# A change to a kernel

A Trainium2 kernel in Tile for eight cores. Each change is traced through the code before it is run; then its result is given, and at the end why.

## The inputs

The reference program's inputs, by name, type and shape, before any split over the cores:

~~~text
x: bfloat16 [4, 32, 32, 16]
L0_conv_M: bfloat16 [32, 32, 1, 32, 32, 1]
L0_conv_Wp: bfloat16 [32, 32, 1, 32, 32, 1]
L0_conv_G: bfloat16 [32, 32, 3, 3, 16, 16]
L1_conv_M: bfloat16 [32, 32, 1, 32, 32, 1]
L1_conv_Wp: bfloat16 [32, 32, 1, 32, 32, 1]
L1_conv_G: bfloat16 [32, 32, 3, 3, 16, 16]
L2_conv_M: bfloat16 [32, 32, 1, 32, 32, 1]
L2_conv_Wp: bfloat16 [32, 32, 1, 32, 32, 1]
L2_conv_G: bfloat16 [32, 32, 3, 3, 16, 16]
L3_conv_h0: bfloat16 [16, 16, 1, 1]
L3_conv_numerators: bfloat16 [4, 16, 16, 8, 8]
L3_conv_denumerator: bfloat16 [16, 16, 8, 8]
~~~

## The kernel

This version passes the check below.

~~~python
import numpy as np
import ml_dtypes
import concourse.bass as bass
import concourse.tile as tile
from concourse import mybir
BF = mybir.dt.bfloat16
F32 = mybir.dt.float32
ALU = mybir.AluOpType
AF = mybir.ActivationFunctionType
AX = mybir.AxisListType
ET = mybir.EngineType
EPS = 1e-5
CORES = ("core_a", "core_b", "hbm")
N_STAGES = 12
OFFS = (0, 1, 2, 3)
def input_shard_spec():
    spec = {}
    for l in range(3):
        spec[f"L{l}_conv_M"] = (CORES, None, None, None, None, None)
        spec[f"L{l}_conv_Wp"] = (CORES, None, None, None, None, None)
        spec[f"L{l}_conv_G"] = (CORES, None, None, None, None, None)
    spec["L3_conv_h0"] = (None, CORES, None, None)
    spec["L3_conv_numerators"] = (None, None, CORES, None, None)
    spec["L3_conv_denumerator"] = (None, CORES, None, None)
    return spec
def _tables():
    bf = ml_dtypes.bfloat16
    p = np.arange(128)
    t = {}
    t["ident"] = np.eye(128, dtype=np.float32).astype(bf)
    slot = np.where(p % 32 < 16, p % 32, 0)
    dm = (slot[:, None] == np.arange(16)[None, :]).astype(np.float32)
    jf = np.concatenate(
        [p[:, None] // 16 == np.arange(8)[None, :], -1.0 * (p[:, None] % 16 == np.arange(16)[None, :])],
        axis=1).astype(np.float32)
    tt, c = (p // 16) % 2, p % 16
    gm = np.zeros((128, 2, 2, 8), np.float32)
    gm[p, 0, tt, c // 2] = 1.0
    gm[p, 1, tt, c // 2] = -1.0
    t["pack"] = np.concatenate(
        [gm.reshape(128, 32), dm, jf, np.stack([tt, 1 - tt], axis=1)], axis=1).astype(np.float32)
    same = (c[:, None] // 2 == c[None, :] // 2)
    t["gsum"] = (same / 2048.0).astype(np.float32)
    neg = np.zeros((4, 16, 32, 16), np.float32)
    for k in range(16):
        neg[:, k, :, k] = -1.0
    t["negi"] = neg.reshape(4, 16, 512).astype(bf)
    t["neg1"] = np.broadcast_to(-np.eye(16, dtype=np.float32).reshape(1, 256), (128, 256)).astype(bf)
    k1, k2 = np.meshgrid(np.arange(32), np.arange(17), indexing="ij")
    k1, k2 = k1.ravel().astype(np.float64), k2.ravel().astype(np.float64)
    tw = np.zeros((65, 2, 640), np.float64)
    w0 = 2 * np.pi / 32
    for s in range(8):
        for u in range(8):
            ph = w0 * (k1 * (s + 1) + k2 * (u + 1))
            tw[s * 8 + u, 0, :544] = np.cos(ph)
            tw[s * 8 + u, 1, :544] = -np.sin(ph)
    for s, u in [(0, j) for j in range(9)] + [(j, 0) for j in range(1, 9)]:
        ph = w0 * (k1 * s + k2 * u)
        tw[64, 0, :544] += np.cos(ph)
        tw[64, 1, :544] += -np.sin(ph)
    tw[64, 0, 544:] = 1.0
    tw = tw.reshape(65, 1280)
    hi = tw.astype(bf)
    t["tw"] = np.stack([hi, (tw - hi.astype(np.float64)).astype(bf)], axis=1).reshape(65, 2560)
    wk = np.where((k2 == 0) | (k2 == 16), 1.0, 2.0) / 1024.0
    s, u = np.meshgrid(np.arange(32), np.arange(32), indexing="ij")
    s, u = s.ravel(), u.ravel()
    ph = w0 * (k1[:, None] * s[None, :] + k2[:, None] * u[None, :])
    ic = np.zeros((2, 640, 1024), np.float64)
    ic[0, :544] = wk[:, None] * np.cos(ph)
    ic[1, :544] = -wk[:, None] * np.sin(ph)
    t["ic"] = ic.reshape(2, 5, 128, 1024).transpose(2, 1, 0, 3).reshape(128, 10240).astype(np.float32).astype(bf)
    u4, v = p // 32, p % 32
    sh = np.zeros((128, 2, 4, 34), np.float32)
    sh[p, 0, u4, v + 1] = 1.0
    sh[p, 1, u4, v] = 1.0
    t["shift"] = sh.reshape(128, 272).astype(bf)
    sel = np.zeros((128, 8, 4, 4), np.float32)
    sel[p, v % 8, u4, v // 8] = 1.0
    t["sel"] = sel.reshape(128, 128).astype(bf)
    ri = np.zeros((8, 128, 4, 4, 32), np.float32)
    v8, i = p // 16, p % 16
    for r in range(8):
        for vb in range(4):
            for q in range(128):
                if i[q] // 2 == r:
                    ri[r, q, vb, i[q] % 2, vb * 8 + v8[q]] = 1.0
    t["ri"] = ri.reshape(8, 128, 512).astype(bf)
    return t
def kernel(tc, ins, outs):
    nc = tc.nc
    out = outs[0]
    tabs = {k: nc.inline_tensor(v, name=f"tab_{k}") for k, v in _tables().items()}
    hp = nc.dram_tensor("h_pad", [16, 2, 32, 64], BF)
    from contextlib import ExitStack
    with ExitStack() as es:
        ctx = es.enter_context
        cst = ctx(tc.sbuf_pool(name="cst", bufs=1))
        wk = ctx(tc.sbuf_pool(name="wk", bufs=2))
        dpool = ctx(tc.sbuf_pool(name="dpool", bufs=3))
        img = ctx(tc.sbuf_pool(name="img", bufs=2))
        psc = ctx(tc.psum_pool(name="psc", bufs=1))
        clk = {"pe": 0.0, "a": 0.0, "d": 0.0}
        freed = [0.0] * 8
        held = set()
        def bank(shape, dt, keep=None):
            i = min((i for i in range(8) if i not in held), key=lambda i: freed[i])
            if keep is not None:
                held.add(i)
                slot_of[keep] = i
            clk["pe"] = max(clk["pe"], freed[i])
            freed[i] = max(clk.values()) + 700
            slot_of["new"] = i
            return psc.tile(shape, dt, name=f"cv{i}")
        slot_of = {}
        def const(name, shape, dt, src, eng):
            tl = cst.tile(shape, dt, name=name)
            eng.dma_start(out=tl[:], in_=src)
            return tl
        X = [[cst.tile([128, 8, 16], BF, name=f"x_{l}_{b}") for b in range(4)] for l in range(3)]
        XO = [[cst.tile([128, 16], BF, name=f"xo_{l}_{b}") for b in range(4)] for l in range(3)]
        XT = [[cst.tile([128, 8, 136], BF, name=f"xt_{l}_{b}") if l or b else None for b in range(4)] for l in range(3)]
        RX = [cst.tile([128, 8, 16], BF, name=f"rx_{b}") for b in range(4)]
        YL = cst.tile([64, 8, 32], BF, name="yl")
        x = ins["x"]
        def load_x(b, eng):
            eng.dma_start(out=X[0][b][:], in_=x[b].rearrange("(k u) v c -> (u v) k c", u=4))
        G = [cst.tile([128, 5, 512], BF, name=f"g_{l}") for l in range(3)]
        taps = {0: (1, 2), 1: (4, 5), 2: (7, 8), 3: (0, 6), 4: (3, 9)}
        def load_g(l, r):
            src = ins[f"L{l}_conv_G"].rearrange("r j h w c f -> r (h w c) j f")
            def go(out, in_):
                nc.sync.dma_start(out=out, in_=in_)
            lo = 32 * r
            dst = G[l][lo:lo + 32].rearrange("p k (j f) -> p k j f", f=16)
            for k in range(3):
                go(dst[:, k], src[r, 48 * k:48 * k + 32])
            go(G[l][lo:lo + 16, 3, :], tabs["negi"][r])
            go(dst[16:32, 3], src[r, 80:96])
            go(dst[0:16, 4], src[r, 32:48])
            go(dst[16:32, 4], src[r, 128:144])
        ones = cst.tile([128, 128], BF, name="ones")
        nc.vector.memset(ones[:], 1.0 / 2048)
        eps = cst.tile([128, 1], F32, name="eps")
        nc.vector.memset(eps[:], EPS)
        warm = cst.tile([128, 1], F32, name="warm")
        load_x(0, nc.sync)
        ident = const("ident", [128, 128], BF, tabs["ident"][:, :], nc.scalar)
        gnat = cst.tile([128, 10, 16, 16], BF, name="gnat")
        nc.sync.dma_start(
            out=gnat[:, 1:10].rearrange("p t c f -> p (t c f)"), in_=ins["L0_conv_G"].rearrange("r j h w c f -> (r j) (h w c f)"))
        nc.scalar.activation(warm[:], eps[:], AF.Sqrt)
        apid = nc.scalar.partition_id()
        for b in (1, 2, 3, 0):
            nc.scalar.dma_start(
                out=XO[0][b][:], in_=x[b, bass.ds(apid * 4, 4)].rearrange("u v c -> (u v) c"))
        HS = {}
        HS["shift"] = const("shift", [128, 2, 136], BF, tabs["shift"][:, :].rearrange("p (h f) -> p h f", h=2), nc.scalar)
        pack = const("pack", [128, 74], F32, tabs["pack"][:, :], nc.sync)
        gmask = pack[:, 0:32].rearrange("p (a h g) -> p a h g", a=2, h=2)
        dmask, jf, edge = pack[:, 32:48], pack[:, 48:72], pack[:, 72:74]
        nc.sync.dma_start(out=gnat[:, 0].rearrange("p c f -> p (c f)"), in_=tabs["neg1"][:, :])
        load_x(1, nc.sync)
        WN, MN, WT, MT, RS = {}, {}, {}, {}, {}
        WB = {}
        def load_wb(l, r, g):
            if l not in WB:
                WB[l] = wk.tile([128, 4, 2, 1024], BF, name="wb")
            src = ins[f"L{l}_conv_Wp"].rearrange("i j a p q b -> i j (a p q b)")[r, 16 + 8 * g:24 + 8 * g]
            nc.sync.dma_start(out=WB[l][:, r, g, :], in_=src.unsqueeze(1).to_broadcast([8, 16, 1024]))
        for r in (0, 2, 1, 3):
            load_wb(0, r, 0)
        def load_wm(l, eng):
            MN[l] = wk.tile([128, 1024], BF, name="mnat")
            WN[l] = wk.tile([128, 1024], BF, name="wnat")
            eng.dma_start(out=MN[l][:], in_=ins[f"L{l}_conv_M"].rearrange("i j a p q b -> (i j) (a p q b)"))
            eng.dma_start(out=WN[l][:], in_=ins[f"L{l}_conv_Wp"].rearrange("i j a p q b -> (i j) (a p q b)"))
        load_x(2, nc.sync)
        for r in (0, 2, 1, 3):
            load_wb(0, r, 1)
        load_x(3, nc.sync)
        load_wm(0, nc.sync)
        pid = nc.sync.partition_id()
        XW2 = [cst.tile([128, 288], BF, name=f"xw_{i}") for i in range(4)]
        for i in (1, 2, 3, 0):
            nc.gpsimd.memset(XW2[i][:], 0.0)
        half = cst.tile([128, 8], F32, name="half")
        nc.gpsimd.memset(half[:], -0.5)
        one1 = cst.tile([128, 1], BF, name="one1")
        nc.gpsimd.memset(one1[:], 1.0)
        Q = [cst.tile([128, 34, 34], BF, name=f"q_{h}") for h in range(2)]
        for q in Q:
            nc.vector.memset(q[:], 0.0)
        A = [[cst.tile([128, 34, 32], BF, name=f"a_{i}_{w}") for w in range(2)] for i in range(2)]
        WZ = [cst.tile([128, 8, 4, 32], BF, name=f"wz_{i}") for i in range(2)]
        FZ = [cst.tile([128, 4, 96], F32, name=f"fz_{i}") for i in range(2)]
        def zeros_early():
            for z in A[1] + A[0][1:]:
                nc.gpsimd.memset(z[:, 0:34:33], 0.0)
        SP = {}
        AD, IMG, R, D, ACC, ST, XD, F = {}, {}, {}, {}, {}, {}, {}, {}
        def use(eng, ns):
            k = "a" if eng is nc.scalar else "d" if eng is nc.vector else None
            if k:
                clk[k] = max(clk[k], clk["pe"]) + ns
        XZ = []
        def zeros_late(n):
            if n == 0:
                for z in WZ + FZ:
                    nc.gpsimd.memset(z[:], 0.0)
                return
            for b in range(4):
                if not b:
                    HS["hs"] = cst.tile([128, 8, 64], BF, name="hs")
                    nc.gpsimd.memset(HS["hs"][:], 0.0)
                z = cst.tile([128, 240], BF, name=f"xz_{b}")
                nc.gpsimd.memset(z[:], 0.0)
                XZ.append(z)
        def gturn(k):
            dst = G[0][:, k].bitcast(F32).rearrange("p (j f) -> p f j", f=8)
            t0, t1 = taps[k]
            src = gnat[:].rearrange("p t c f -> p (t c f)").bitcast(F32).rearrange(
                "p (t c f) -> p f t c", c=16, f=8)[:, :, t0:t1 + 1:t1 - t0, :]
            nc.vector.transpose(dst, src)
        def warm_pe(n):
            junk = bank([128, 512], F32)
            for _ in range(n):
                nc.tensor.matmul(junk[:, 0:128], ones[:], ones[:], start=True, stop=True)
        def turn(l, which):
            nat = (MN if which == "m" else WN)[l]
            ps = bank([128, 8, 128], BF)
            for k in range(8):
                nc.tensor.transpose(ps[:, k, :], nat[:, 128 * k:128 * k + 128], ident[:])
            if which == "m":
                tl = wk.tile([128, 8, 128], BF, name="mt")
                MT[l] = tl
                nc.scalar.copy(tl[:], ps[:])
                use(nc.scalar, 1000)
                freed[slot_of["new"]] = clk["a"] + 100
            else:
                WT[l] = WZ[l % 2]
                nc.vector.tensor_copy(
                    WT[l][:, :, :, 0:16], ps[:].rearrange("p k (r j) -> p k r j", r=4)[:, :, :, 0:16])
                use(nc.vector, 400)
                freed[slot_of["new"]] = clk["d"] + 100
        def rowsum(l):
            ps = bank([128, 1], F32)
            for k in range(8):
                nc.tensor.matmul(ps[:], MT[l][:, k, :], one1[:], start=(k == 0), stop=(k == 7))
            RS[l] = wk.tile([128, 1], F32, name="rs")
            nc.scalar.copy(RS[l][:], ps[:])
        def square(l, b, eng):
            x2 = wk.tile([128, 128], BF, name="x2")
            xf = X[l][b][:].rearrange("p k c -> p (k c)")
            eng.tensor_tensor(out=x2[:], in0=xf, in1=xf, op=ALU.mult)
            ST[l, b] = [x2]
            use(eng, 400)
        def moments(l, b):
            x2 = ST[l, b][0]
            xf = X[l][b][:].rearrange("p k c -> p (k c)")
            ps = bank([128, 2, 128], F32)
            clk["pe"] += 300
            nc.tensor.matmul(ps[:, 0, :], ones[:], xf, start=True, stop=True)
            nc.tensor.matmul(ps[:, 1, :], ones[:], x2[:], start=True, stop=True)
            me = wk.tile([128, 2, 8], F32, name="me")
            nc.vector.tensor_reduce(
                out=me[:], in_=ps[:].rearrange("p q (k g e) -> p q g k e", k=8, g=8), axis=AX.XY, op=ALU.add)
            ST[l, b].append(me)
            use(nc.vector, 330)
            freed[slot_of["new"]] = clk["d"] + 100
        def variance(l, b, eng):
            me = ST[l, b][1]
            va = wk.tile([128, 8], F32, name="va")
            eng.tensor_tensor(out=va[:], in0=me[:, 0], in1=me[:, 0], op=ALU.mult)
            eng.tensor_tensor(out=va[:], in0=me[:, 1], in1=va[:], op=ALU.subtract)
            eng.tensor_scalar(out=va[:], in0=va[:], scalar1=0.0, scalar2=EPS, op0=ALU.max, op1=ALU.add)
            ST[l, b].append(va)
        def affine(l, b, eng):
            _, me, va = ST[l, b]
            ad = cst.tile([128, 2, 8], F32, name=f"ad_{l}_{b}")
            if eng is nc.vector:
                sq = wk.tile([128, 8], F32, name="sq")
                nc.scalar.activation(sq[:], va[:], AF.Sqrt)
                eng.reciprocal(ad[:, 0], sq[:])
            else:
                eng.tensor_tensor(out=ad[:, 0], in0=va[:], in1=half[:], op=ALU.pow)
            eng.tensor_tensor(out=ad[:, 1], in0=me[:, 0], in1=ad[:, 0], op=ALU.mult)
            AD[l, b] = ad
            pr = wk.tile([128, 2, 2, 8], F32, name="pr")
            eng.tensor_tensor(
                out=pr[:], in0=ad[:].unsqueeze(2).to_broadcast([128, 2, 2, 8]),
                in1=gmask, op=ALU.mult)
            ST[l, b].append(pr)
        def columns(l, b):
            pr = ST[l, b][3]
            sd = wk.tile([128, 4], F32, name="sd")
            if l or b:
                src, dst = pr[:].rearrange("p a h g -> p a (h g)"), sd[:, 0:2]
            else:
                src, dst = pr[:].rearrange("p a h g -> p (a h) g"), sd[:]
            nc.vector.tensor_reduce(out=dst, in_=src, axis=AX.X, op=ALU.add)
            ST[l, b].append(sd)
            use(nc.vector, 100)
        def widen(l, b, eng):
            xd = wk.tile([128, 8, 8, 16], BF, name="xd", bufs=1)
            eng.tensor_copy(xd[:], X[l][b][:].unsqueeze(2).to_broadcast([128, 8, 8, 16]))
            XD[l, b] = xd
            use(eng, 335)
        def planes(l, b, rows=((0, 32),)):
            sd = ST[l, b][4]
            pss = []
            for i in range(2):
                xd = XD[l, b]
                ps = bank([128, 32, 32], BF)
                for k in range(8):
                    nc.tensor.transpose(
                        ps[:, 4 * k:4 * k + 4, :].rearrange("p u v -> p (u v)"),
                        xd[:, k].rearrange("p a c -> p (a c)"), ident[:])
                pss.append(ps)
            mine = slot_of["new"]
            q0, q1 = Q
            clk["pe"] += 700
            IMG[l, b] = [None] * 3
            for lo, hi in rows:
                nc.vector.tensor_scalar(
                    out=q1[:, 1 + lo:1 + hi, 1:33], in0=pss[0][:, lo:hi], scalar1=sd[:, 1:2], scalar2=sd[:, 3:4],
                    op0=ALU.mult, op1=ALU.add)
                use(nc.vector, 720)
                nc.scalar.activation(
                    q0[:, 1 + lo:1 + hi, 1:33], pss[-1][:, lo:hi], AF.Identity, bias=sd[:, 2:3], scale=sd[:, 0:1])
                clk["a"] = max(clk["a"], clk["d"])
                use(nc.scalar, 1100)
                freed[mine] = clk["a"] + 100
                yield
        def plane_of(l, b):
            sd = ST[l, b][4]
            pair = A[b % 2]
            src = XT[l][b][:].rearrange("p r (u v) -> p (r u) v", v=34)
            nc.vector.tensor_scalar(
                out=pair[0][:, 1:33], in0=src[:, :, 0:32], scalar1=sd[:, 0:1], scalar2=sd[:, 1:2],
                op0=ALU.mult, op1=ALU.add)
            use(nc.vector, 600)
            nc.scalar.activation(
                pair[1][:, 1:33], src[:, :, 1:33], AF.Identity, bias=sd[:, 1:2], scale=sd[:, 0:1])
            use(nc.scalar, 1000)
            for w in range(2):
                side = pair[w][:, 1:33, 31 * w]
                nc.gpsimd.tensor_scalar(
                    out=side, in0=side, scalar1=edge[:, w:w + 1], scalar2=None, op0=ALU.mult)
            IMG[l, b] = pair + [None]
            down(l, b)
        def down(l, b):
            t = img.tile([128, 32, 32], BF, name="ib")
            src = A[b % 2][1]
            for r in range(4):
                for h in range(2):
                    lo = 32 * r + 16 * h
                    nc.sync.dma_start(
                        out=t[lo:lo + 16], in_=src[32 * r + 16:32 * r + 32, 2 * h:2 * h + 32])
            IMG[l, b][2] = t
        def taps_of(l, b, n, eng, lo=0, hi=34):
            q0, q1 = Q
            hi = min(hi, 32 if n else 34)
            IMG[l, b][0:2] = A[b % 2]
            if n == 0:
                t, in0, in1 = A[b % 2][0], q0[:, :, 0:32], q1[:, :, 1:33]
            elif n == 1:
                t, in0, in1 = A[b % 2][1][:, 1:33], q0[:, 1:33, 1:33], q1[:, 1:33, 2:34]
            else:
                if lo == 0:
                    IMG[l, b][2] = img.tile([128, 32, 32], BF, name="ib")
                t, in0, in1 = IMG[l, b][2], q0[:, 0:32, 2:34], q1[:, 2:34, 2:34]
            eng.tensor_tensor(out=t[:, lo:hi], in0=in0[:, lo:hi], in1=in1[:, lo:hi], op=ALU.add)
            use(eng, 20 * (hi - lo))
        def first(l, bs):
            n = len(bs)
            ps = bank([128, n, 16], F32)
            clk["pe"] += 200 * n
            for i, b in enumerate(bs):
                for k in range(8):
                    nc.tensor.matmul(ps[:, i], MT[l][:, k, :], X[l][b][:, k, :], start=(k == 0), stop=(k == 7))
            f = wk.tile([128, n, 8, 2], F32, name=f"f{n}", bufs=2)
            nc.scalar.copy(f[:].rearrange("p n g e -> p n (g e)"), ps[:])
            use(nc.scalar, 100)
            for i, b in enumerate(bs):
                F[l, b] = f[:, i]
        def first_end(l, b):
            f, ad = F[l, b], AD[l, b]
            sh = [128, 8, 2]
            nc.gpsimd.tensor_tensor(out=f, in0=f, in1=ad[:, 0].unsqueeze(2).to_broadcast(sh), op=ALU.mult)
            t = wk.tile([128, 8], F32, name="ft")
            nc.gpsimd.tensor_scalar(out=t[:], in0=ad[:, 1], scalar1=RS[l][:], scalar2=None, op0=ALU.mult)
            nc.gpsimd.tensor_tensor(out=f, in0=f, in1=t[:].unsqueeze(2).to_broadcast(sh), op=ALU.subtract)
            r = cst.tile([128, 16], F32, name=f"r_{l}_{b}")
            nc.gpsimd.tensor_tensor(out=r[:], in0=f.rearrange("p g e -> p (g e)"), in1=XO[l][b][:], op=ALU.add)
            R[l, b] = r
        def wpart(l, b, ks):
            if 0 in ks:
                ACC[l, b] = bank([128, 16, 16], F32, "acc")
            acc = ACC[l, b][:].rearrange("p j f -> p (j f)")
            for k in ks:
                if k == 7:
                    for g in range(2):
                        for r in range(4):
                            nc.tensor.matmul(
                                acc[32 * r:32 * r + 32, 0:16], FZ[b % 2][:, r, 32 * g:32 * g + 32], jf[:, 8:24],
                                start=False, stop=False, tile_position=(0, 32 * r))
                for r in range(4):
                    nc.tensor.matmul(
                        acc[32 * r:32 * r + 32, :], WT[l][:, k, r, :],
                        D[l, b, k // 4][:, r, 256 * (k % 4):256 * (k % 4) + 256],
                        start=(k == 0), stop=(k == 7), tile_position=(0, 32 * r))
            clk["pe"] += 131 * len(ks) + 330
        def fuse(l, b, eng):
            sp = SP[l, b]
            ss = wk.tile([128, 4, 2], F32, name="ss")
            eng.tensor_tensor(out=ss[:], in0=sp[:, :, :, 0], in1=sp[:, :, :, 1], op=ALU.add)
            fz = FZ[b % 2][:, :, 16:96].rearrange("p r (g s) -> p r g s", s=40)[:, :, :, 0:8]
            sh = [128, 4, 2, 8]
            eng.tensor_tensor(
                out=fz, in0=ss[:].unsqueeze(3).to_broadcast(sh),
                in1=jf[:, 0:8].unsqueeze(1).unsqueeze(1).to_broadcast(sh), op=ALU.mult)
        def wend(l, b, fast):
            acc = ACC[l, b]
            xn = XO[l + 1][b][:] if l < 2 else XZ[b][:, 112:128]
            pr = wk.tile([128, 16, 16], F32, name="prod")
            mask = dmask.unsqueeze(2).to_broadcast([128, 16, 16])
            if fast:
                nc.vector.tensor_tensor(out=pr[:], in0=acc[:], in1=mask, op=ALU.mult)
                sec = wk.tile([128, 16], F32, name="sec")
                nc.vector.tensor_reduce(out=sec[:], in_=pr[:].rearrange("p j f -> p f j"), axis=AX.X, op=ALU.add)
                nc.vector.tensor_tensor(out=xn, in0=R[l, b][:], in1=sec[:], op=ALU.subtract)
            else:
                nc.scalar.copy(pr[:], acc[:])
                use(nc.scalar, 290)
                tt = nc.gpsimd.tensor_tensor
                tt(out=pr[:], in0=pr[:], in1=mask, op=ALU.mult)
                for n in (8, 4, 2, 1):
                    tt(out=pr[:, 0:n], in0=pr[:, 0:n], in1=pr[:, n:2 * n], op=ALU.add)
                tt(out=xn, in0=R[l, b][:], in1=pr[:, 0], op=ALU.subtract)
            held.discard(slot_of["acc"])
            freed[slot_of["acc"]] = max(clk["pe"], clk["a"])
            if l < 2:
                share(X[l + 1][b], xn, sems[4 * l + b])
                widen_own(l + 1, b)
        def widen_own(l, b):
            nc.gpsimd.tensor_copy(
                XW2[b][:].rearrange("p (h q) -> p h q", h=2)[:, :, 0:128].rearrange(
                    "p h (r k) -> p h r k", k=32)[:, :, :, 0:16],
                XO[l][b][:].unsqueeze(1).unsqueeze(1).to_broadcast([128, 2, 4, 16]))
        def turn_own(l, b):
            ps = bank([128, 136], F32)
            for h in range(2):
                nc.tensor.matmul(ps[:], XW2[b][:, 128 * h:128 * h + 128], HS["shift"][:, h], start=(h == 0), stop=(h == 1))
            xt = wk.tile([128, 136], BF, name="xto")
            nc.scalar.copy(xt[:], ps[:])
            use(nc.scalar, 250)
            share(XT[l][b], xt[:], sems[13 + 4 * l + b])
        def share(dst, src, sem, pat="R p f -> S p R f"):
            inc = cc.remote_dma_broadcast_einops(dst[:], src, remote_sem=sem, repeat=pat)
            cc.wait_inc(sem, inc, acquire=[dst[:]])
        def filt_load():
            HS["tw"] = const("tw", [65, 2, 2, 640], BF, tabs["tw"][:, :].rearrange("p (h a f) -> p h a f", h=2, a=2), nc.sync)
            HS["ic"] = cst.tile([128, 5, 2, 1024], BF, name="big")
            HS["sel"] = const("sel", [128, 8, 16], BF, tabs["sel"][:, :].rearrange("p (a f) -> p a f", a=8), nc.sync)
            HS["gsum"] = const("gsum", [128, 128], F32, tabs["gsum"][:, :], nc.sync)
            HS["ri"] = const(
                "ri", [128, 4, 128], BF, tabs["ri"][bass.ds(pid, 1)].rearrange("o p (a f) -> p (o a) f", a=4), nc.sync)
            nat = cst.tile([64, 64], BF, name="tapnat")
            nc.sync.dma_start(out=nat[0:32], in_=ins["L3_conv_denumerator"].rearrange("i j s t -> (i j) (s t)"))
            nc.sync.dma_start(out=nat[32:64], in_=ins["L3_conv_numerators"][0].rearrange("i j s t -> (i j) (s t)"))
            h0 = cst.tile([32, 1], BF, name="h0")
            nc.sync.dma_start(out=h0[:], in_=ins["L3_conv_h0"].rearrange("i j a b -> (i j) (a b)"))
            HS["nat"], HS["h0"] = nat, h0
        def filt_ic(q):
            nc.sync.dma_start(
                out=HS["ic"][:, q].rearrange("p a f -> p (a f)"), in_=tabs["ic"][:, 2048 * q:2048 * q + 2048])
        def filt_spec():
            tp = cst.tile([65, 64], BF, name="taps")
            nc.gpsimd.memset(tp[64:65, 0:32], 1.0)
            nc.gpsimd.memset(tp[64:65, 32:64], 0.0)
            ps = bank([64, 64], BF)
            nc.tensor.transpose(ps[:], HS["nat"][:], ident[0:64, 0:64])
            nc.scalar.copy(tp[0:64, :], ps[:])
            HS["tp"] = tp
        def filt_freq():
            tp = HS["tp"]
            sp = cst.tile([128, 5, 2, 64], F32, name="spec")
            for lo, hi in ((0, 4), (4, 5)):
                ps = bank([128, hi - lo, 2, 64], F32)
                for q in range(lo, hi):
                    for a in range(2):
                        for h in range(2):
                            nc.tensor.matmul(ps[:, q - lo, a, :], HS["tw"][:, h, a, 128 * q:128 * q + 128], tp[:],
                                             start=(h == 0), stop=(h == 1))
                nc.scalar.copy(sp[:, lo:hi], ps[:])
            ar, br = sp[:, :, 0, 0:32], sp[:, :, 0, 32:64]
            ai, bi = sp[:, :, 1, 0:32], sp[:, :, 1, 32:64]
            t = [cst.tile([128, 5, 32], F32, name=f"ht{i}") for i in range(4)]
            hh = cst.tile([128, 5, 2, 32], BF, name="hh")
            HS["hh"], HS["t"] = hh, t
            HS["ops"] = [
                (t[0][:], ar, ar, ALU.mult), (t[1][:], ai, ai, ALU.mult), (t[0][:], t[0][:], t[1][:], ALU.add),
                (t[1][:], br, ar, ALU.mult), (t[2][:], bi, ai, ALU.mult), (t[1][:], t[1][:], t[2][:], ALU.add),
                (hh[:, :, 0, :], t[1][:], t[0][:], ALU.mult),
                (t[2][:], bi, ar, ALU.mult), (t[3][:], br, ai, ALU.mult), (t[2][:], t[2][:], t[3][:], ALU.subtract),
                (hh[:, :, 1, :], t[2][:], t[0][:], ALU.mult)]
        def filt_ops(lo, hi):
            for dst, a, b, op in HS["ops"][lo:hi]:
                nc.gpsimd.tensor_tensor(out=dst, in0=a, in1=b, op=op)
        def filt_rec(q):
            t = HS["t"]
            nc.vector.reciprocal(t[0][:, q], t[0][:, q])
            use(nc.vector, 220)
        def filt_taps():
            ps = bank([128, 256], F32)
            n = 0
            for q in range(5):
                for a in range(2):
                    for g in range(4):
                        nc.tensor.matmul(
                            ps[32 * g:32 * g + 32, :], HS["hh"][:, q, a, :], HS["ic"][:, q, a, 256 * g:256 * g + 256],
                            start=(n == 0), stop=(n == 9), tile_position=(0, 32 * g))
                    n += 1
            hs = HS["hs"]
            nc.scalar.copy(hs[:, :, 32:64], ps[:].rearrange("p (u v) -> p u v", v=32))
            nc.vector.tensor_scalar(
                out=hs[0:32, 0, 32:33], in0=ps[0:32, 0:1], scalar1=HS["h0"][:], scalar2=None, op0=ALU.add)
            for g in range(4):
                nc.sync.dma_start(
                    out=hp[:, :, 8 * g:8 * g + 8, :].rearrange("i j u m -> (i j) u m"), in_=hs[32 * g:32 * g + 32])
            pw = cst.tile([128, 64, 56], BF, name="pw")
            for v8 in range(8):
                nc.sync.dma_start(
                    out=pw[16 * v8:16 * v8 + 16],
                    in_=hp[:, :, :, 8 - v8:64 - v8].rearrange("i j u m -> i (j u) m"))
            HS["pw"] = pw
        def filt_blocks(vb):
            if vb == 0:
                HS["p4"] = cst.tile([128, 4, 32, 2, 32], BF, name="big")
                HS["n3"] = cst.tile([128, 4, 4, 32], BF, name="n3")
            nc.gpsimd.tensor_copy(
                HS["p4"][:, vb].rearrange("p u j t -> p j u t"),
                HS["pw"][:, :, 24 - 8 * vb:56 - 8 * vb].rearrange("p (j u) t -> p j u t", j=2))
        def spread(b):
            ps = bank([128, 16], F32)
            for rho in range(8):
                nc.tensor.matmul(
                    ps[:], XZ[b][:, 112 - 16 * rho:240 - 16 * rho], HS["sel"][:, rho, :],
                    start=(rho == 0), stop=(rho == 7))
            xs = cst.tile([128, 16], BF, name=f"xs_{b}")
            nc.scalar.copy(xs[:], ps[:])
            use(nc.scalar, 200)
            share(RX[b], xs[:], sems[8 + b])
        def sums(b):
            s3 = cst.tile([128, 2], F32, name=f"s3_{b}")
            xf = RX[b][:].rearrange("p r f -> p (r f)")
            junk = wk.tile([128, 128], BF, name="junk")
            nc.scalar.activation(junk[:], xf, AF.Square, accum_out=s3[:, 1:2])
            nc.vector.tensor_reduce(out=s3[:, 0:1], in_=xf, axis=AX.X, op=ALU.add)
            use(nc.scalar, 400)
            use(nc.vector, 200)
            HS["s3", b] = s3
        def group(b, eng):
            ps = bank([128, 2], F32)
            nc.tensor.matmul(ps[:], HS["gsum"][:], HS["s3", b][:], start=True, stop=True)
            me = cst.tile([128, 2], F32, name=f"me3_{b}")
            if eng is nc.vector:
                eng.tensor_copy(me[:], ps[:])
            else:
                nc.scalar.copy(me[:], ps[:])
            va = cst.tile([128, 3], F32, name=f"va3_{b}")
            if eng is nc.vector:
                nc.scalar.activation(va[:, 1:2], ps[:, 1:2], AF.Identity, bias=eps[:])
            eng.tensor_scalar(
                out=va[:, 0:1], in0=me[:, 0:1], scalar1=me[:, 0:1], scalar2=me[:, 1:2], op0=ALU.mult, op1=ALU.min)
            if eng is nc.vector:
                sq = cst.tile([128, 1], F32, name=f"sq3_{b}")
                nc.scalar.activation(sq[:], va[:, 0:1], AF.Sqrt, bias=va[:, 1:2], scale=-1.0)
                eng.reciprocal(va[:, 2:3], sq[:])
                use(nc.scalar, 200)
            else:
                eng.tensor_scalar(
                    out=va[:, 1:2], in0=me[:, 1:2], scalar1=va[:, 0:1], scalar2=EPS, op0=ALU.subtract, op1=ALU.add)
                eng.tensor_tensor(out=va[:, 2:3], in0=va[:, 1:2], in1=half[:, 0:1], op=ALU.pow)
            HS["g3", b] = (me, va)
            use(eng, 300)
        def norm(b, eng):
            me, va = HS["g3", b]
            src = RX[b][:].rearrange("p r (u w) -> p w (r u)", w=4)
            eng.tensor_scalar(
                out=HS["n3"][:, :, b, :], in0=src, scalar1=me[:, 0:1], scalar2=va[:, 2:3],
                op0=ALU.subtract, op1=ALU.mult)
            use(eng, 400)
        def last(lo, hi, sem, parts=(16,)):
            nb = hi - lo
            y = bank([128, nb, 32], F32, f"y{lo}")
            for w in range(4):
                for b in range(lo, hi):
                    nc.tensor.matmul(
                        y[:, b - lo, :], HS["ri"][:, w, :], RX[b][:].rearrange("p r (u w) -> p w (r u)", w=4)[:, w],
                        start=(w == 0 and b == lo), stop=False)
            m = 0
            for top in parts:
                while m < top:
                    for w in range(4):
                        nc.tensor.matmul(
                            y[:, :, 2 * m:32], HS["p4"][:, w, 2 * m:2 * m + 2].rearrange("p d j t -> p (d j t)"),
                            HS["n3"][:, w, lo:hi, 0:32 - 2 * m], start=False, stop=(m == 15 and w == 3))
                    m += 1
                yield
            yh = cst.tile([64, nb, 33], F32, name=f"yh_{lo}")
            nc.gpsimd.memset(yh[:], 0.0)
            nc.scalar.copy(yh[:, :, 1:33], y[64:128])
            ys = cst.tile([64, nb, 32], BF, name=f"ys_{lo}")
            nc.vector.tensor_tensor(out=ys[:], in0=y[0:64], in1=yh[:, :, 0:32], op=ALU.add)
            if nb == 1:
                dst, src, pat = YL, ys[:, 0, :], "R p f -> S p R f"
            else:
                dst, src, pat = YA3, ys[:], "R p b f -> S p R b f"
            share(dst, src, sem, pat)
        def store(b):
            o = wk.tile([32, 32, 8, 2], BF, name="osb", bufs=4)
            for h in range(2):
                z = bank([32, 4, 64], BF)
                for r in range(4):
                    src = YL[:, 4 * h + r, :] if b == 3 else YA3[:, 4 * h + r, b, :]
                    nc.tensor.transpose(z[:, r, :], src, ident[0:64, 0:64])
                dst, src = o[:, :, 4 * h:4 * h + 4, :], z[:].rearrange("s r (j t) -> s t r j", j=2)
                if h:
                    nc.scalar.copy(dst, src)
                else:
                    nc.vector.tensor_copy(dst, src)
            nc.sync.dma_start(out=out[b].rearrange("s t c -> s (t c)"), in_=o[:].rearrange("s t r j -> s (t r j)"))
        YA3 = cst.tile([64, 8, 3, 32], BF, name="ya3")
        bufs_in = [X[l][b][:] for l in range(1, 3) for b in range(4)] + [XT[l][b][:] for l in range(3) for b in range(4) if l or b] + [RX[b][:] for b in range(4)] + [YA3[:], YL[:]]
        with tc.collective(replica_groups=[list(range(8))], shared_outs=bufs_in, sems=25) as cc:
            with tc.manual_schedule(engines={ET.PE, ET.Activation, ET.DVE, ET.Pool, ET.SP}):
                sems = list(cc.sems)
                vec, pool = nc.vector, nc.gpsimd
                warm_pe(14)
                square(0, 0, vec)
                widen(0, 0, vec)
                moments(0, 0)
                warm_pe(12)
                variance(0, 0, vec)
                affine(0, 0, vec)
                columns(0, 0)
                pl = planes(0, 0, ((0, 18), (18, 32)))
                next(pl)
                gturn(0)
                warm_pe(18)
                for b in (1, 2, 3):
                    widen_own(0, b)
                square(0, 1, pool)
                gturn(1)
                taps_of(0, 0, 0, vec, 0, 19)
                gturn(2)
                gturn(3)
                taps_of(0, 0, 1, vec, 0, 18)
                gturn(4)
                taps_of(0, 0, 2, pool, 0, 17)
                list(pl)
                for n, lo in ((0, 19), (1, 18), (2, 17)):
                    taps_of(0, 0, n, pool, lo, 34)
                square(0, 2, pool)
                zeros_early()
                clk["d"] = 3000
                hooks = {}
                def at(st, chunk, fn, *a):
                    hooks.setdefault(8 * st + chunk, []).append((fn, a))
                for st in range(N_STAGES):
                    l, b = divmod(st, 4)
                    l2, b2 = divmod(st + 2, 4)
                    l1, b1 = divmod(st + 1, 4)
                    l0, b0 = divmod(st - 1, 4)
                    c1 = 2 if st else 5
                    if l2 < 3 and st:
                        at(st, 1, square, l2, b2, pool)
                    if st:
                        at(st, c1, fuse, l0, b0, vec)
                    if l1 < 3:
                        at(st, c1, plane_of, l1, b1)
                    if st % 4 == 2 and l < 2:
                        at(st, 0, turn, l + 1, "m")
                    if st % 4 == 2 and l < 2:
                        at(st, c1, rowsum, l + 1)
                    if st % 4 == 0 and st:
                        at(st, c1, turn, l, "w")
                    if st == 1:
                        at(st, c1, rowsum, 0)
                    if st == 8:
                        at(st, c1, filt_taps)
                    if st == 10:
                        at(st, c1, spread, 0)
                    if st == 11:
                        at(st, c1, spread, 1)
                        at(st, c1, group, 0, pool)
                    if 2 <= st < 10:
                        at(st, c1, turn_own, (st - 2) // 4 + 1, b2)
                    if l2 < 3:
                        at(st, c1, moments, l2, b2)
                        if st:
                            at(st, c1, first, l2, [b2] if st > 1 else [0, 1, 2, 3])
                        at(st, c1, variance, l2, b2, pool)
                    if st:
                        at(st, c1, wpart, l0, b0, range(8))
                        if st == 1:
                            at(st, c1, first_end, 0, 0)
                        at(st, c1, wend, l0, b0, st == N_STAGES - 1)
                    if l2 < 3:
                        at(st, 5 if st else 6, affine, l2, b2, pool)
                        at(st, 7, columns, l2, b2)
                        if st > 1:
                            at(st, 7, first_end, l2, b2)
                at(1, 7, first_end, 0, 1)
                at(2, 6, first_end, 0, 2)
                at(2, 7, first_end, 0, 3)
                at(0, 1, turn_own, 0, 1)
                at(0, 1, moments, 0, 1)
                at(0, 1, variance, 0, 1, pool)
                at(0, 2, turn_own, 0, 2)
                at(0, 2, turn_own, 0, 3)
                at(0, 3, affine, 0, 1, vec)
                hooks[5].insert(0, (columns, (0, 1)))
                hooks[8 + 2].insert(0, (turn, (0, "w")))
                hooks[8 + 2].insert(0, (turn, (0, "m")))
                at(0, 6, zeros_late, 0)
                for l in (1, 2):
                    for r in range(4):
                        at(4 * l - 4 + r, 6, load_g, l, r)
                        for g in range(2):
                            at(4 * l - 3 + (r + 1) // 2, 6, load_wb, l, r, g)
                    at(4 * l - 3, 4, load_wm, l, nc.sync)
                for q in range(5):
                    at(4 + q // 2, 7, filt_ic, q)
                at(1, 6, filt_load)
                at(1, 7, zeros_late, 1)
                at(2, 5, filt_spec)
                at(3, 5, filt_freq)
                at(4, 7, filt_ops, 0, 3)
                for q in range(5):
                    at(5, 2 + q, filt_rec, q)
                for i in range(2):
                    at(5 + i, 7, filt_ops, 3 + 4 * i, 5 + 4 * i)
                    at(6 + i, 0, filt_ops, 5 + 4 * i, 7 + 4 * i)
                for st, chunk, vb in ((10, 6, 0), (11, 1, 1), (11, 2, 2), (11, 4, 3)):
                    at(st, chunk, filt_blocks, vb)
                at(10, 6, sums, 0)
                at(11, 2, norm, 0, pool)
                at(11, 3, sums, 1)
                at(11, 4, spread, 2)
                at(11, 4, group, 1, pool)
                at(11, 5, norm, 1, pool)
                at(11, 6, sums, 2)
                at(11, 7, group, 2, pool)
                at(11, 7, wpart, 2, 3, range(0, 6))
                at(11, 7, norm, 2, pool)
                ps_of = {}
                def fused_in(r, q):
                    return (r % 2, 2 + r % 2) if q < 2 * N_STAGES - 1 else (r % 2, 2)
                def is_fused(r, n):
                    return n % 4 in fused_in(r, n // 4)
                fused_at = sorted(5 * n + 4 + OFFS[r] for r in range(4) for n in range(8 * N_STAGES)
                                  if is_fused(r, n))
                total = 8 * N_STAGES
                for t in range(5 * total + max(OFFS)):
                    if t % 5 == 0:
                        for fn, a in hooks.pop(t // 5, []):
                            fn(*a)
                    for r in range(4):
                        tau = t - OFFS[r]
                        if not 0 <= tau < 5 * total:
                            continue
                        n, k = divmod(tau, 5)
                        st, u = divmod(n, 8)
                        l, b = divmod(st, 4)
                        h, u = divmod(u, 4)
                        fused = is_fused(r, n)
                        before = sum(p < u for p in fused_in(r, n // 4))
                        u = before if fused else u - before
                        if k == 0:
                            ps_of[r] = bank([128, 512], F32, r)
                            if r == 0 and n % 4 == 0:
                                D[l, b, h] = dpool.tile([128, 4, 1024], BF, name="d")
                                if h == 0:
                                    SP[l, b] = wk.tile([128, 4, 2, 2], F32, name="sp", bufs=3)
                        ps = ps_of[r]
                        im = IMG[l, b][max(0, k - 2)][32 * r:32 * r + 32]
                        dy = (0, 1, 2, 1, 0)[k]
                        g = G[l][32 * r:32 * r + 32, k, :]
                        if fused:
                            nc.tensor.matmul(
                                ps[:], g[:, 256 + 128 * u:384 + 128 * u],
                                im[:, 16 * h + dy:16 * h + dy + 16, :].rearrange("p u v -> p (u v)"),
                                start=(k == 0), stop=(k == 4), tile_position=(32 * r, 0))
                        else:
                            for c in (0, 1):
                                y = 16 * h + 8 * u + 4 * c + dy
                                nc.tensor.matmul(
                                    ps[:, 256 * c:256 * c + 256],
                                    im[:, y:y + 4, :].rearrange("p u v -> p (u v)"), g[:, 0:256],
                                    start=(k == 0 and c == 0), stop=(k == 4 and c == 1), tile_position=(32 * r, 0))
                        if k == 4:
                            held.discard(slot_of[r])
                        if k == 4 and fused:
                            junk = wk.tile([128, 512], BF, name="fj")
                            nc.vector.scalar_tensor_tensor(
                                out=junk[:], in0=ps[:], scalar=0.0, in1=WB[l][:, r, u, 512 * h:512 * h + 512],
                                op0=ALU.min, op1=ALU.mult, accum_out=SP[l, b][:, r, u, h:h + 1])
                            clk["d"] = max(clk["d"], clk["pe"] + 330) + 602
                            freed[slot_of[r]] = clk["d"] + 60
                        elif k == 4:
                            d = D[l, b, h][:, r, 512 * u:512 * u + 512]
                            now = clk["pe"] + 330
                            while fused_at and fused_at[0] < t:
                                fused_at.pop(0)
                            due = now + 263 * (fused_at[0] - t) if fused_at else 1e12
                            done = max(clk["d"], now) + 598
                            if done + max(0, done - due) < max(clk["a"], now) + 478:
                                clk["d"] = max(clk["d"], now) + 598
                                freed[slot_of[r]] = clk["d"] + 60
                                nc.vector.tensor_scalar(
                                    out=d, in0=ps[:], scalar1=-1.0, scalar2=0.0, op0=ALU.mult, op1=ALU.max)
                            else:
                                clk["a"] = max(clk["a"], now) + 478
                                freed[slot_of[r]] = clk["a"] + 60
                                nc.scalar.activation(d, ps[:], AF.Relu, scale=-1.0)
                    clk["pe"] += 263
                fuse(2, 3, vec)
                wpart(2, 3, range(6, 8))
                wend(2, 3, True)
                early = last(0, 3, sems[12], (6, 16))
                next(early)
                spread(3)
                next(early)
                sums(3)
                list(early)
                group(3, vec)
                norm(3, vec)
                list(last(3, 4, sems[13]))
                for b in range(4):
                    store(b)
~~~

## The check

Each version is built for the chip and then run in the instruction-level simulator with its race detector on. The run must end, and the outputs must be finite and agree with the reference within bounds. A version can fail by a data race, a semaphore race, a deadlock, NaN or inf, wrong values, a read of memory that it has not written, or a refusal by the build. The simulator fills memory that was never written with NaN and refuses most reads of bytes that still belong to an earlier tile. Tile gives a tile its slot at its first write; tiles of one tag take their slots in the order in which the code first writes them, while other ready work may be reordered; a deadlock over slots is found when the kernel is built. The race detector takes semaphore waits and drains, with what follows from them, as order. Queue order serves between TensorE's matmuls and transposes, except in the row-tile case below; on another engine it does not order a compute instruction's write after an earlier compute instruction's read, whatever the distance. It also counts as data races, when nothing orders them, two engines on one PSUM bank and 32-partition quadrant, reads included; two matmuls from different row tiles of one tiling mode into one bank and quadrant; and two Pool instructions in which different Q7 cores both read or both write the same 16 partitions, the cores being counted from each operand's start partition. A wait on an engine's compute instruction covers its earlier compute instructions. Most reads of SBUF or PSUM bytes last written under another tensor's name are refused, padding included.

## Change 1, to the kernel above

~~~diff
--- before.py
+++ after.py
@@ -140,6 +140,10 @@
             go(dst[16:32, 3], src[r, 80:96])
             go(dst[0:16, 4], src[r, 32:48])
             go(dst[16:32, 4], src[r, 128:144])
+        apid = nc.gpsimd.partition_id()
+        for b in (1, 2, 3, 0):
+            nc.gpsimd.dma_start(
+                out=XO[0][b][:], in_=x[b, bass.ds(apid * 4, 4)].rearrange("u v c -> (u v) c"))
         ones = cst.tile([128, 128], BF, name="ones")
         nc.vector.memset(ones[:], 1.0 / 2048)
         eps = cst.tile([128, 1], F32, name="eps")
@@ -148,13 +152,11 @@
         load_x(0, nc.sync)
         ident = const("ident", [128, 128], BF, tabs["ident"][:, :], nc.scalar)
         gnat = cst.tile([128, 10, 16, 16], BF, name="gnat")
-        nc.sync.dma_start(
-            out=gnat[:, 1:10].rearrange("p t c f -> p (t c f)"), in_=ins["L0_conv_G"].rearrange("r j h w c f -> (r j) (h w c f)"))
+        gsrc = ins["L0_conv_G"].rearrange("r j h w c f -> (r j) (h w c f)")
+        for lo, hi in ((0, 5), (5, 9)):
+            nc.sync.dma_start(
+                out=gnat[:, 1 + lo:1 + hi].rearrange("p t c f -> p (t c f)"), in_=gsrc[:, 256 * lo:256 * hi])
         nc.scalar.activation(warm[:], eps[:], AF.Sqrt)
-        apid = nc.scalar.partition_id()
-        for b in (1, 2, 3, 0):
-            nc.scalar.dma_start(
-                out=XO[0][b][:], in_=x[b, bass.ds(apid * 4, 4)].rearrange("u v c -> (u v) c"))
         HS = {}
         HS["shift"] = const("shift", [128, 2, 136], BF, tabs["shift"][:, :].rearrange("p (h f) -> p h f", h=2), nc.scalar)
         pack = const("pack", [128, 74], F32, tabs["pack"][:, :], nc.sync)
@@ -323,13 +325,16 @@
             clk["pe"] += 700
             IMG[l, b] = [None] * 3
             for lo, hi in rows:
-                nc.vector.tensor_scalar(
-                    out=q1[:, 1 + lo:1 + hi, 1:33], in0=pss[0][:, lo:hi], scalar1=sd[:, 1:2], scalar2=sd[:, 3:4],
-                    op0=ALU.mult, op1=ALU.add)
-                use(nc.vector, 720)
+                if lo == 0:
+                    nc.vector.tensor_scalar(
+                        out=q1[:, 1 + lo:1 + hi, 1:33], in0=pss[0][:, lo:hi], scalar1=sd[:, 1:2], scalar2=sd[:, 3:4],
+                        op0=ALU.mult, op1=ALU.add)
+                    use(nc.vector, 520)
                 nc.scalar.activation(
-                    q0[:, 1 + lo:1 + hi, 1:33], pss[-1][:, lo:hi], AF.Identity, bias=sd[:, 2:3], scale=sd[:, 0:1])
-                clk["a"] = max(clk["a"], clk["d"])
+                    q0[:, 1 + lo:1 + hi, 1:33], pss[1][:, lo:hi], AF.Identity, bias=sd[:, 2:3], scale=sd[:, 0:1])
+                if lo:
+                    nc.scalar.activation(
+                        q1[:, 1 + lo:1 + hi, 1:33], pss[0][:, lo:hi], AF.Identity, bias=sd[:, 3:4], scale=sd[:, 1:2])
                 use(nc.scalar, 1100)
                 freed[mine] = clk["a"] + 100
                 yield
@@ -650,18 +655,19 @@
                 pl = planes(0, 0, ((0, 18), (18, 32)))
                 next(pl)
                 gturn(0)
-                warm_pe(18)
+                taps_of(0, 0, 0, vec, 0, 19)
+                list(pl)
                 for b in (1, 2, 3):
                     widen_own(0, b)
+                    turn_own(0, b)
+                warm_pe(18)
                 square(0, 1, pool)
                 gturn(1)
-                taps_of(0, 0, 0, vec, 0, 19)
                 gturn(2)
                 gturn(3)
                 taps_of(0, 0, 1, vec, 0, 18)
                 gturn(4)
                 taps_of(0, 0, 2, pool, 0, 17)
-                list(pl)
                 for n, lo in ((0, 19), (1, 18), (2, 17)):
                     taps_of(0, 0, n, pool, lo, 34)
                 square(0, 2, pool)
@@ -675,7 +681,7 @@
                     l2, b2 = divmod(st + 2, 4)
                     l1, b1 = divmod(st + 1, 4)
                     l0, b0 = divmod(st - 1, 4)
-                    c1 = 2 if st else 5
+                    c1 = 2 if st else 4
                     if l2 < 3 and st:
                         at(st, 1, square, l2, b2, pool)
                     if st:
@@ -717,15 +723,12 @@
                 at(1, 7, first_end, 0, 1)
                 at(2, 6, first_end, 0, 2)
                 at(2, 7, first_end, 0, 3)
-                at(0, 1, turn_own, 0, 1)
                 at(0, 1, moments, 0, 1)
-                at(0, 1, variance, 0, 1, pool)
-                at(0, 2, turn_own, 0, 2)
-                at(0, 2, turn_own, 0, 3)
-                at(0, 3, affine, 0, 1, vec)
-                hooks[5].insert(0, (columns, (0, 1)))
-                hooks[8 + 2].insert(0, (turn, (0, "w")))
-                hooks[8 + 2].insert(0, (turn, (0, "m")))
+                at(0, 1, variance, 0, 1, vec)
+                at(0, 1, affine, 0, 1, vec)
+                at(0, 2, columns, 0, 1)
+                at(0, 7, turn, 0, "m")
+                at(0, 7, turn, 0, "w")
                 at(0, 6, zeros_late, 0)
                 for l in (1, 2):
                     for r in range(4):
@@ -755,11 +758,11 @@
                 at(11, 5, norm, 1, pool)
                 at(11, 6, sums, 2)
                 at(11, 7, group, 2, pool)
-                at(11, 7, wpart, 2, 3, range(0, 6))
+                at(11, 7, wpart, 2, 3, range(0, 4))
                 at(11, 7, norm, 2, pool)
                 ps_of = {}
                 def fused_in(r, q):
-                    return (r % 2, 2 + r % 2) if q < 2 * N_STAGES - 1 else (r % 2, 2)
+                    return (r % 2, 2 + r % 2) if q < 2 * N_STAGES - 1 else ((0, 1), (0, 2), (0, 1), (1, 2))[r]
                 def is_fused(r, n):
                     return n % 4 in fused_in(r, n // 4)
                 fused_at = sorted(5 * n + 4 + OFFS[r] for r in range(4) for n in range(8 * N_STAGES)
@@ -829,7 +832,7 @@
                                 nc.scalar.activation(d, ps[:], AF.Relu, scale=-1.0)
                     clk["pe"] += 263
                 fuse(2, 3, vec)
-                wpart(2, 3, range(6, 8))
+                wpart(2, 3, range(4, 8))
                 wend(2, 3, True)
                 early = last(0, 3, sems[12], (6, 16))
                 next(early)
@@ -839,6 +842,10 @@
                 list(early)
                 group(3, vec)
                 norm(3, vec)
-                list(last(3, 4, sems[13]))
-                for b in range(4):
+                late = last(3, 4, sems[13], (6, 16))
+                next(late)
+                for b in range(3):
                     store(b)
+                list(late)
+                for b in (3,):
+                    store(b)
~~~

### Trace

1. Hunks in order.
 - XO loads move from the scalar queue to the gpsimd queue, with `nc.gpsimd.partition_id()`.
 - The `gnat[:, 1:10]` load becomes two DMAs.
 - `planes`: for `lo == 0` DVE writes `q1`; for `lo == 18` ACT writes both `q0` and `q1`, reading `pss[1]` and `pss[0]`.
 - Prologue: `taps_of(0,0,0,vec,0,19)` and `list(pl)` come earlier; `turn_own(0,b)` joins `widen_own(0,b)`; `warm_pe(18)` comes later.
 - `c1` at stage 0 goes from 5 to 4.
 - Stage 0 hooks: the `turn_own` hooks go, variance and affine of (0,1) run on DVE at chunk 1, columns at 2, `turn(0,"m")` and `turn(0,"w")` at (0,7).
 - `wpart(2,3)` splits 0..3 and 4..7; the last half-stage gets new fused sets.
 - Tail: `last(3,4)` runs in two parts with `store(0..2)` between them.

2. XO loads. `nc.gpsimd.dma_start(out=XO[0][b][:], ...)` moves bf16 to bf16, [128,16], with `apid*4` from the same engine's register. `XO` and `x` are defined above the new place. The Trainium skill lets the POOL queue issue plain DMAs. Readers are `widen_own` (b = 1,2,3) and `first_end` (all b), under the same name, so Tile gives them the completion wait. 128 rows of 32 bytes, four times, is a small descriptor load. Closed by the RAW dependency on `XO[0][b]`.

3. `gnat`. Row length is 3·3·16·16 = 2304. Trip one is slots 1..5 from columns 0..1279 (5·256); trip two is slots 6..9 from 1280..2303 (4·256). Slot 0 still comes from `neg1`. `gturn(0)` uses taps 1 and 2, `gturn(1)` 4 and 5, `gturn(2)` 7 and 8, `gturn(3)` 0 and 6, `gturn(4)` 3 and 9. All are written.

4. `planes`. First trip: DVE writes `q1` rows 1..18 and ACT writes `q0` rows 1..18. Second trip: ACT writes rows 19..32 of both. Is `sd[:,3:4]` defined? `columns(0,0)` takes the else branch and fills four columns. `scale=sd[:, 1:2]`, `bias=sd[:, 3:4]` match the old scalar1 and scalar2, so the values agree. An ACT read of bf16 PSUM is legal at element alignment.

5. Can the DVE and ACT reads of `pss[0]` collide in one bank? Both belong to one tile, and Tile serializes two engines on one bank within a tensor, whatever the rows. The new ACT read is therefore placed behind the DVE read. The memset of `q1` on DVE precedes the ACT write by the same tracking. Row by row the later ACT write (19..32) is disjoint from what early taps read, as the next step shows.

6. Early taps. `taps_of(...,0,...,0,19)` reads `q0[0:19]` and `q1[0:19]`: row 0 is the memset zero, rows 1..18 come from the first trip. Tap 1, rows 0..17, reads q rows 1..18. Tap 2, rows 0..16, reads `q0` 0..16 and `q1` 2..18. The remaining parts (19.., 18.., 17..) are emitted after `list(pl)`. Does resuming the generator reset `IMG`? `IMG[l, b] = [None] * 3` stands before the loop and runs only on the first `next`. Closed.

7. PSUM slots around the generator. A bank taken again before its last reader is emitted would be dangerous. Before the change `warm_pe(18)` sat between `next(pl)` and `list(pl)`; now only `gturn(0)` and a DVE add sit there, neither of which calls `bank`. The two banks inside `planes` are picked from unchanged clock state, since everything before it is untouched. Later picks shift with `clk`, but every non-held tile has its readers emitted before the next `bank` call, so a different pick only changes waiting time.

8. `turn_own` before the loop. Order for b=1: `widen_own` on Pool (XW2 memset earlier, XO by DMA), two matmuls with `HS["shift"]`, ACT copy to `xto`, share on `sems[13+b]`, i.e. 14, 15, 16. `xto` has two slots, so b=3's ACT copy waits for the first send to finish reading. Does that send wait for anything later on ACT, PE or Pool? Its source is already written and its destination `XT[0][1]` has its first reader in `plane_of(0,1)` at (0,4), later in the code. Each core's sends precede its own reads, so no ring of cores forms. The ready signalling inside `cc` is not printed, but each of these three destinations has only this one write, as before.

9. Semaphores. Indices are 4l+b (0..7), 8+b, 12, 13 and 14..24. Nothing is duplicated and no increment is added or dropped, 25 in all.

10. Stage 0 statistics. `ST[0,1]` is appended in order: `square` before the loop, `moments`, `variance`, `affine` at (0,1), `columns` at (0,2). So index 4 is `sd` when `plane_of(0,1)` runs at (0,4). `variance` on DVE uses only SBUF operands, with ops it already used for (0,0). At (0,4) `moments(0,2)` needs `square(0,2,pool)`, which is before the loop; `affine(0,2)` follows at 6 and `columns(0,2)` at 7. The two-slot tags `me`, `va`, `pr`, `sd` rotate one old user out at a time: `sd(0,2)` takes the slot of `sd(0,0)`, last read in `list(pl)`.

11. `plane_of(0,1)` at chunk 4 writes `A[1]`, while stage 0 convolves from `A[0]`. The border rows of `A[1]` are cleared by `zeros_early` before the loop. No overwrite of a live plane.

12. `turn(0,"w")` at (0,7) writes `WZ[0][..., 0:16]`. Could the memset come after it and erase the weights? `zeros_late(0)`, which clears `WZ`, is at (0,6), earlier by one chunk. `turn(0,"m")` is also before `rowsum(0)` and `first` at (1,2). `mnat` and `wnat` are loaded by `load_wm(0)`. Closed by the (0,6)/(0,7) order.

13. Fused sets for q=23: r0 (0,1), r1 (0,2), r2 (0,1), r3 (1,2). Each has two fused chunks, u=0 and 1. Unfused: r0 chunks 2,3 give u=0,1; r1 chunks 1,3 give 1-1=0 and 3-2=1; r2 as r0; r3 chunks 0,3 give 0 and 1. Both D halves and both SP entries are written for each r.

14. `wpart(2,3,range(0,4))` at (11,7) reads only `D[2,3,0]`, complete after chunk 3 even with the offset of 3. The old range also touched h=1. The rest, k=4..7, runs after the loop, with `start` only at k=0 and the FZ terms at k=7 after `fuse(2,3,vec)`. `acc` stays held throughout. The three `dpool` slots suffice: `D[2,2,*]` is released by `wpart(2,2)` at (11,2), before `D[2,3,1]` is first written in chunk 4.

15. Tail. `next(late)` issues m=0..5 into the bank held as `y3`; `store(0..2)` then takes other banks because `y0` and `y3` both remain in `held`. Resuming adds m=6..15 without `start`, and transposes into other banks cannot clear that bank's bits: the Trainium skill limits clearing to the output's own 2 KiB bank. `store(0..2)` reads `YA3`, shared by `list(early)` beforehand. PE now waits for `YA3` before finishing `late`; every core sends its `YA3` part before reaching that wait, so no cycle across cores. `store(3)` reads `YL` after the share in `list(late)`. The `osb` tag has four buffers for four stores.

16. Weighing. No change leaves a read without a writer or reuses a bank early. The riskiest new access is the ACT read of `pss[0]` beside the DVE read; it closes by same-tile bank tracking. Next is the earlier `turn_own` sharing, which closes because each send precedes the first `XT[0][b]` reader on every core. The forecast is a pass, with residual doubt about the unprinted handling of the collective and of Pool-queue loads.

Verdict before the run: it passes the check (chance of passing: 83 in 100).

### Result

The version passed the check.

## Why change 1 passed

A near version read memory that it had not written, or went out of bounds:

~~~text
concourse.bass_interp.WorkerFailure: Worker process crashed during simulation: 1 (exit code 1), 2 (exit code 1), 3 (exit code 1), 4 (exit code 1), 6 (exit code 1), 7 (exit code 1), 8 (exit code 1)
Worker 1 raised RuntimeError: Attempt to read data for sbuf tensor d_5632 (id: 492) accessed memory that's potentially conflicting with
- d_4963 (line 789, id: 444)
(The other workers' errors are in this exception's `raised`, and on stderr.)
~~~

From that version to this one:

~~~diff
--- before.py
+++ after.py
@@ -759,5 +759,5 @@
                 at(11, 6, sums, 2)
                 at(11, 7, group, 2, pool)
-                at(11, 7, wpart, 2, 3, range(0, 6))
+                at(11, 7, wpart, 2, 3, range(0, 4))
                 at(11, 7, norm, 2, pool)
                 ps_of = {}
@@ -833,5 +833,5 @@
                     clk["pe"] += 263
                 fuse(2, 3, vec)
-                wpart(2, 3, range(6, 8))
+                wpart(2, 3, range(4, 8))
                 wend(2, 3, True)
                 early = last(0, 3, sems[12], (6, 16))
~~~

The place where it could most easily have broken is the early `wpart` for (2,3). Change 1 moves the last half-stage to the fused sets `((0, 1), (0, 2), (0, 1), (1, 2))[r]`. Fused chunks write no `d`, so strips 0 and 2 now first write half 1 at its third chunk, n=94.

Row tiles finish chunk n at t=5n+4+OFFS[r], and hooks of stage 11, chunk 7 run at t=475. The first 512 columns of `D[2,3,1]` are written at t=474 for r=0, 470 for r=1, 476 for r=2 and 467 for r=3. `range(0, 6)` makes k=4 and 5 read exactly those columns for every r, so the r=2 read is issued one step before its write. With the kernel's earlier sets `(r % 2, 2)`, r=2 wrote them at t=471.

`range(0, 4)` reads only `D[2,3,0]`, complete at t=461; `wpart(2, 3, range(4, 8))` runs after the loop.

The near run reports `d_5632` conflicting with `d_4963`, both of tag `d` with `bufs=3`. The pair is likely `D[2,3,1]` over the slot of `D[2,2,0]`. The deciding rule comes from the message and the check: most reads of bytes still belonging to an earlier tile are refused.

On a chip. No chip run of this version is shown, and a pass in the simulator leaves that open.

The trace in hindsight. The forecast was right. Step 14 decided it: "reads only `D[2,3,0]`, complete after chunk 3" is the protection, though neither it nor step 13 counts that r=2 writes its first columns of half 1 at t=476, after the hook at 475. Step 16 ranked the read of `pss[0]` as riskiest instead.

Step 7 is false: "every non-held tile has its readers emitted before the next `bank` call". `planes` calls `bank` twice before either tile is read; they differ because the first pick raises its own `freed`.

Step 8 left the `cc` signalling open. `cc.wait_inc` itself executes nothing here; later accesses of the acquired buffers wait. The pass settles that doubt and the one over Pool-queue loads for the simulator.

To carry over. When the chunks that write a tile are reassigned among row tiles, recompute for each row tile the step at which its part is first written, and compare it with the step at which an early consumer of that part is issued.
